# A change to a kernel

A Trainium2 kernel in Tile for eight cores. Each change is traced through the code before it is run; then its result is given, and at the end why.

## The inputs

From the reference program:

~~~python
kernel_name = 'mk_conv_preact_d2_conv_nchw384_ee4bc8'
~~~

The reference program's inputs, by name, type and shape, before any split over the cores:

~~~text
x: bfloat16 [16, 384, 32, 32]
L0_conv_qkv_w: bfloat16 [1152, 384]
L0_conv_proj_w: bfloat16 [384, 384]
L0_conv_proj_b: bfloat16 [384]
L1_conv_Wf: bfloat16 [384, 384]
L1_conv_bf: bfloat16 [384]
L1_conv_Wv: bfloat16 [384, 384]
L1_conv_bv: bfloat16 [384]
L1_conv_Wp: bfloat16 [384, 384]
L1_conv_bp: bfloat16 [384]
L1_conv_sim_alpha: bfloat16 [1]
L1_conv_sim_beta: bfloat16 [1]
~~~

## The kernel

This version passes the check below. Parts that the changes do not touch are left out, as marked.

~~~python
import concourse.bass as bass
import concourse.tile as tile
from concourse import mybir
from concourse.libnrt import (
    PhysicalAddress,
    get_dma_mask_from_physical,
    logical_to_physical_core_id,
)
BF = mybir.dt.bfloat16
F32 = mybir.dt.float32
AF = mybir.ActivationFunctionType
AL = mybir.AluOpType
AX = mybir.AxisListType
ET = mybir.EngineType
CORES = 8
P = 128
C = 384
KT = 3
N = 1024
HN = 512
HD0 = 32
SCALE = HD0 ** -0.5
EPS_GN = 1e-5
EPS2 = 1e-24
ALL = [list(range(CORES))]
def input_shard_spec():
    return {"x": (("core_a", "core_b"), None, None, None)}
def _phys(arm, rank):
    return logical_to_physical_core_id(
        arm.logical - arm.logical % CORES + rank, arm.node_id_4, trn_type="TRN2"
    )
def _bc(ap, axis, n):
    a = ap.unsqueeze(axis)
    shape = list(a.shape)
    shape[axis] = n
    return a.to_broadcast(shape)
class K:
    pass
def kernel(tc, ins, outs):
    nc = tc.nc
    out = outs[0]
    from contextlib import ExitStack
    with ExitStack() as es:
        _body(tc, nc, ins, out, es)
class Step:
    def __init__(self, fn, pe=0, dve=0, need=0, gap=0, due=None, cols=None):
        self.cols = int(pe * 1.9) if cols is None else cols
        self.fn, self.pe, self.dve, self.need, self.gap, self.due = fn, pe, dve, need, gap, due
class Banks:
    def __init__(self, pool):
        self.pool, self.ids, self.pos = pool, [7], 0
    def use(self, ids):
        self.ids, self.pos = list(ids), 0
    def _next(self, dtype):
        b = self.ids[self.pos % len(self.ids)]
        self.pos += 1
        w = HN if dtype == F32 else 2 * HN
        return self.pool.tile([P, w], dtype, name=f"b{b}_{w}", offset=b * 2048)
    def full(self, dtype=F32):
        return self._next(dtype)
    def small(self, dtype=F32):
        return self._next(dtype)
def _body(tc, nc, ins, out, es):
    pool = lambda name, bufs: es.enter_context(tc.sbuf_pool(name=name, bufs=bufs))
    cp = pool("const", 1)
    pp = pool("probs", 4)
    x3 = pool("x3", 3)
    d2 = pool("d2", 2)
    l1 = pool("l1s", 1)
    sp = pool("small", 3)
    psum = es.enter_context(tc.psum_pool(name="ps", bufs=1))
    bk = Banks(psum)
    x = ins["x"]
    hb = nc.sync.partition_id() % 2
    xf = x.rearrange("b (k p) h w -> b p k (h w)", p=P)
    V, A, G, T = nc.vector, nc.scalar, nc.gpsimd, nc.tensor
    g = G
    rounds = []
    for idx, kind in enumerate(("whole", "half", "half")):
        r = K()
        r.idx, r.half = idx, kind == "half"
        r.nch = 1 if r.half else 2
        rounds.append(r)
    last = rounds[-1]
    def load_x(r):
        r.x = x3.tile([P, KT, N], BF, name="x")
        for k in range(KT):
            if r.half:
                s = 1 + r.idx
                nc.sync.dma_start(r.x[:, k, 0:HN], xf[s, :, k, bass.ds(hb * HN, HN)])
                nc.sync.dma_start(
                    r.x[:, k, HN:N], xf[s, :, k, bass.ds(HN - hb * HN, HN)]
                )
            else:
                nc.sync.dma_start(
                    r.x[:, k, :], xf[bass.ds(hb, 1), :, k, :].rearrange("b p n -> p (b n)")
                )
    load_x(rounds[0])
    wq3 = [d2.tile([P, KT, HN], BF, name="xn1"), d2.tile([P, KT, HN], BF, name="xn1"),
           d2.tile([P, KT, HN], BF, name="f2")]
    wsrc = ins["L0_conv_qkv_w"].rearrange("(t p) c -> p t c", p=P)
    for t in (0, 3, 6, 7, 8, 1, 4, 2, 5):
        nc.sync.dma_start(wq3[t // 3][:, t % 3, 0:C], wsrc[:, t, :])
    names = ("L0_conv_proj_w", "L1_conv_Wf", "L1_conv_Wv", "L1_conv_Wp")
    wn = {}
    for nm, tag in zip(names, ("f", "f", "y", "y")):
        wn[nm] = d2.tile([P, KT, HN], BF, name=tag)
        nc.sync.dma_start(wn[nm][:, :, 0:C], ins[nm].rearrange("(t p) c -> p t c", p=P))
    def vec(nm, eng):
        b = cp.tile([P, KT], BF, name="b_" + nm)
        with nc.allow_non_contiguous_dma(reason="bias vectors"):
            nc.sync.dma_start(b[:], ins[nm].rearrange("(k p) -> p k", p=P))
        f = cp.tile([P, KT], F32, name="f_" + nm)
        eng.tensor_copy(f[:], b[:])
        return f
    ident = cp.tile([P, P], BF, name="ident")
    V.memset(ident[:], 1.0)
    g.affine_select(
        out=ident[:], in_=ident[:], compare_op=AL.is_equal, fill=0.0, base=0,
        pattern=[[-1, P]], channel_multiplier=1,
    )
    def band(t, pattern, base, mult, width, value):
        V.memset(t, value)
        g.affine_select(
            out=t, in_=t, compare_op=AL.is_ge, fill=0.0, base=base,
            pattern=pattern, channel_multiplier=mult,
        )
        g.affine_select(
            out=t, in_=t, compare_op=AL.is_ge, fill=0.0, base=width - 1 - base,
            pattern=[[-s, n] for s, n in pattern], channel_multiplier=-mult,
        )
    neghalf = cp.tile([P, 32], F32, name="neghalf")
    V.memset(neghalf[:], -0.5)
    ind = cp.tile([P, KT, 32], F32, name="ind")
    band(ind[:], [[P, KT], [-12, 32]], 0, 1, 12, 1.0 / 12.0)
    indT = cp.tile([32, C], F32, name="indT")
    band(indT[:], [[1, C]], 0, -12, 12, 1.0)
    wqkvT = cp.tile([P, KT, 9 * P], BF, name="wqkvT")
    wT = {nm: cp.tile([P, KT, C], BF, name="T_" + nm) for nm in wn}
    pjT, wfT, wvT, wpT = (wT[n] for n in names)
    def tr_w(jobs, act=False):
        ps = bk.full(BF)
        for b, (src, _) in enumerate(jobs):
            for k in range(KT):
                T.transpose(
                    ps[:, b * HN + k * P : b * HN + (k + 1) * P], src[:, k * P : (k + 1) * P], ident[:]
                )
        for b, (_, dst) in enumerate(jobs):
            (A.copy if act else V.tensor_copy)(
                dst, ps[:, b * HN : b * HN + C].rearrange("p (k c) -> p k c", k=KT)
            )
    def tr_qkv(ts, act):
        tr_w([(wq3[t // 3][:, t % 3, 0:C], wqkvT[:, :, t * P : (t + 1) * P]) for t in ts], act)
    def group_aggr(st, nchunk):
        mv = sp.tile([P, KT, 2], F32, name="mv")
        for k in range(KT):
            V.bn_aggr(mv[:, k, :], st[:, k, 0:nchunk, :].rearrange("p n s -> p (n s)"))
        sq = sp.tile([P, KT], F32, name="sq")
        V.tensor_tensor(sq[:], mv[:, :, 0], mv[:, :, 0], op=AL.mult)
        V.tensor_tensor(mv[:, :, 1], mv[:, :, 1], sq[:], op=AL.add)
        return mv
    def group_stats(mv):
        ps = bk.small()
        for k in range(KT):
            T.matmul(
                ps[0:32, 0:2], lhsT=ind[:, k, :], rhs=mv[:, k, :], start=k == 0, stop=k == KT - 1
            )
        gs = sp.tile([32, 2], F32, name="gs")
        V.tensor_copy(gs[:], ps[0:32, 0:2])
        return gs
    def group_rstd(gs, on_pool=True):
        sq = sp.tile([32, 1], F32, name="gsq")
        V.tensor_tensor(sq[:], gs[:, 0:1], gs[:, 0:1], op=AL.mult)
        gr = sp.tile([32, 2], F32, name="gr")
        V.tensor_copy(gr[:, 0:1], gs[:, 0:1])
        va = sp.tile([32, 1], F32, name="va")
        V.scalar_tensor_tensor(va[:], gs[:, 1:2], EPS_GN, sq[:], op0=AL.add, op1=AL.subtract)
        if on_pool:
            g.tensor_tensor(gr[:, 1:2], va[:], neghalf[0:32, 0:1], op=AL.pow)
            return gr
        I32 = mybir.dt.int32
        y = sp.tile([32, 1], F32, name="gy")
        a = sp.tile([32, 1], F32, name="ga")
        V.tensor_scalar(a[:].bitcast(I32), va[:].bitcast(I32), 1, None, op0=AL.logical_shift_right)
        V.tensor_scalar(
            y[:].bitcast(I32), a[:].bitcast(I32), -1.0, float(0x5F3759DF), op0=AL.mult, op1=AL.add
        )
        for it in range(3):
            V.scalar_tensor_tensor(a[:], y[:], -0.5, y[:], op0=AL.mult, op1=AL.mult)
            V.tensor_tensor(a[:], a[:], va[:], op=AL.mult)
            V.scalar_tensor_tensor(
                gr[:, 1:2] if it == 2 else y[:], a[:], 1.5, y[:], op0=AL.add, op1=AL.mult
            )
        return gr
    def group_coeffs(gr):
        ps = bk.small()
        for k in range(KT):
            T.matmul(
                ps[:, 2 * k : 2 * k + 2], lhsT=indT[:, k * P : (k + 1) * P], rhs=gr[:],
                start=True, stop=True,
            )
        co = sp.tile([P, KT, 2], F32, name="co")
        V.tensor_copy(co[:], ps[:, 0 : 2 * KT].rearrange("p (k s) -> p k s", k=KT))
        return co
    def bn1(r, k, h):
        if k + h == 0:
            r.st = sp.tile([P, KT, 2, 6], F32, name="st")
        if True:
            V.bn_stats(r.st[:, k, h, :], r.x[:, k, h * HN : (h + 1) * HN])
    def gn1m(r):
        r.mv = group_aggr(r.st, 2)
    def gn1a(r):
        r.gs = group_stats(r.mv)
    def gn1b(r):
        r.gr = group_rstd(r.gs)
    def gn1c(r):
        r.co = group_coeffs(r.gr)
    def xn1(r, k, eng):
        if k == 0:
            r.xn = d2.tile([P, KT, N], BF, name="xn")
        eng.tensor_scalar(
            r.xn[:, k, :], r.x[:, k, :], r.co[:, k, 0:1], r.co[:, k, 1:2],
            op0=AL.subtract, op1=AL.mult,
        )
    def alloc_qkv(r):
        h = "h" if r.half else ""
        pl = d2 if r.half else l1
        r.q = pl.tile([P, KT, r.nch * HN], BF, name="q" + h)
        r.k = x3.tile([P, KT, N], BF, name="k")
        r.v = x3.tile([P, 8, 12, 33], BF, name="v")
        g.memset(r.v[:, :, :, 32:33], 1.0)
        r.on = [None] * r.nch
        r.o = [None] * r.nch
    def qk_proj(r, dst, wt, t, ch, act=False):
        ps = bk.full()
        for k in range(KT):
            T.matmul(
                ps[:], lhsT=wqkvT[:, k, wt * P : (wt + 1) * P],
                rhs=r.xn[:, k, ch * HN : (ch + 1) * HN], start=k == 0, stop=k == KT - 1,
            )
        (A.copy if act else V.tensor_copy)(dst()[:, t, ch * HN : (ch + 1) * HN], ps[:])
    def v_proj(r, mt):
        ps = bk.full()
        for k in range(KT):
            T.matmul(
                ps[:, 0:C], lhsT=r.xn[:, k, mt * P : (mt + 1) * P],
                rhs=wqkvT[:, k, 6 * P : 9 * P], start=k == 0, stop=k == KT - 1,
            )
        V.tensor_copy(r.v[:, mt, :, 0:32], ps[:, 0:C].rearrange("p (h d) -> p h d", h=12))
    FULL = lambda fn, gap=0, due=None: Step(fn, 790, 690, 1, gap, due)
    def qstep(r, t, c):
        return FULL(lambda: qk_proj(r, lambda: r.q, t, t, c), 0, r.first + 24 * t + 96 * c)
    def kstep(r, t, c):
        return FULL(
            lambda: qk_proj(r, lambda: r.k, 3 + t, t, c), 0, r.first + 24 * t + 12 * c
        )
    def vstep(r, m):
        return Step(lambda: v_proj(r, m), 600, 560, 1, 0, r.first + 3 * m + (12 if r.idx == 0 else 4))
    def prep_chain(r):
        c = [Step(lambda: load_x(r), 0, 0, 0, 0)]
        c += [Step(lambda k=k, h=h: bn1(r, k, h), 0, 700, 0, 6 if k + h == 0 else 0) for k in range(KT) for h in range(2)]
        c += [
            Step(lambda: gn1m(r), 0, 600, 0, 0), Step(lambda: gn1a(r), 80, 150, 1, 2),
# ... lines 264 to 274 left out
    rcall = cp.tile([P, 16, 12], F32, name="rcall")
    ogrp = K()
    ogrp.n = 0
    def pv(r, ch, gi, m, i, pt, pi):
        if m == 0 and i == 0:
            ogrp.bank = psum.tile([P, HN], F32, name="o_ps", offset=6 * 2048)
            ogrp.t = ogrp.bank[:, 0:396].rearrange("p (n h d) -> p n h d", n=4, h=3)
        for nt in range(4):
# ... lines 283 to 287 left out
        if m == 7 and i == 2:
            if gi == 0:
                r.on[ch] = x3.tile([P, 4, C], BF, name="on")
# ... lines 291 to 297 left out
    def warm(n):
        for _ in range(n):
            T.matmul(
                ogrp.bank[:, 396:512], lhsT=ident[:], rhs=wqkvT[:, 0, 0:116], start=False,
                stop=True, skip_group_check=True,
            )
    def o_tr(r, ch, cts, act=False):
        if 0 in cts:
            r.o[ch] = d2.tile([P, KT, HN], BF, name="o")
        ps = bk.full(BF)
        for b, ct in enumerate(cts):
            for nt in range(4):
                T.transpose(
                    ps[:, b * HN + nt * P : b * HN + (nt + 1) * P],
                    r.on[ch][:, nt, ct * P : (ct + 1) * P], ident[:],
                )
        n = len(cts)
        (A.copy if act else V.tensor_copy)(
            r.o[ch][:, cts[0] : cts[0] + n, :].rearrange("p c n -> p (c n)"), ps[:, 0 : n * HN]
        )
    def proj_res(r, ch, ot):
        if ot == 0:
            if ch == 0:
                r.x1 = [None] * r.nch
                r.st2 = sp.tile([P, KT, 2, 6], F32, name="st")
            r.x1[ch] = (d2 if ch == 0 else l1).tile([P, KT, HN], BF, name=f"x1_{ch}")
        ps = bk.full()
        for k in range(KT):
            T.matmul(
                ps[:], lhsT=pjT[:, k, ot * P : (ot + 1) * P],
                rhs=r.o[ch][:, k, :], start=k == 0, stop=k == KT - 1,
            )
        V.scalar_tensor_tensor(
            r.x1[ch][:, ot, :], ps[:], pb[:, ot : ot + 1], r.x[:, ot, ch * HN : (ch + 1) * HN],
            op0=AL.add, op1=AL.add,
        )
    def bn2(r, ch, ot):
        V.bn_stats(r.st2[:, ot, ch, :], r.x1[ch][:, ot, :])
    def gn2m(r):
        r.mv2 = group_aggr(r.st2, r.nch)
    def gn2a(r):
        r.gs2 = group_stats(r.mv2)
        if r.half:
            gs = r.gs2
            r.peer = sp.tile([32, 2], F32, name="peer")
            with tc.collective(
                replica_groups=ALL, shared_outs=[r.peer[:]], sems=1, alternate_barrier_sems=True
            ) as cc:
                (recv,) = cc.sems
                for arm in tc.SwitchCoreId([ET.Pool]):
                    rank = arm.logical % CORES
                    tgt = _phys(arm, rank ^ 1)
                    pa = PhysicalAddress.from_phys(tgt)
                    mask = get_dma_mask_from_physical(arm.pa.phys, tgt)
                    low = mask & -mask
                    cc.remote_dma(
                        r.peer[:], gs[:], remote_sem=recv, pid=pa.pnc, routing_id=pa.rid,
                        dma_engine_mask=low,
                    )
                cc.wait_inc(recv, 1, acquire=[r.peer[:]])
    def gn2b(r):
        gs = r.gs2
        if r.half:
            av = sp.tile([32, 2], F32, name="av")
            V.tensor_tensor(av[:], gs[:], r.peer[:], op=AL.add)
            gs = sp.tile([32, 2], F32, name="gs")
            V.tensor_scalar(gs[:], av[:], 0.5, None, op0=AL.mult)
        r.gr2 = group_rstd(gs, on_pool=r is last)
    def gn2c(r):
        r.co2 = group_coeffs(r.gr2)
    def l1_chain(r, ch, fast=False):
        s = K()
        S = []
        x1 = lambda: r.x1[ch]
        def norm2(k):
            if k == 0:
                s.xn = d2.tile([P, KT, HN], BF, name="xn1")
            V.tensor_scalar(
                s.xn[:, k, :].rearrange("p (f w h) -> p w f h", f=2, w=16),
                x1()[:, k, :].rearrange("p (w f h) -> p w f h", f=2, w=16),
                r.co2[:, k, 0:1], r.co2[:, k, 1:2], op0=AL.subtract, op1=AL.mult,
            )
        def pooled(k):
            if k == 0:
                s.xs = d2.tile([P, KT, 32], F32, name="xs")
                s.xp = d2.tile([P, KT, 32], BF, name="xp")
            v = x1()[:, k, :].rearrange("p (a w f h b) -> p f a h w b", a=4, w=4, f=2, b=4)
            for f in range(2):
                V.tensor_reduce(
                    s.xs[:, k, f * 16 : (f + 1) * 16].rearrange("p (a h) -> p a h", a=4),
                    v[:, f], axis=AX.XY, op=AL.add,
                )
        def pooled2():
            V.tensor_scalar(s.xs[:], s.xs[:], 1.0 / 16.0, None, op0=AL.mult)
            for k in range(KT):
                V.tensor_scalar(
                    s.xs[:, k, :], s.xs[:, k, :], r.co2[:, k, 0:1], r.co2[:, k, 1:2],
                    op0=AL.subtract, op1=AL.mult,
                )
            V.tensor_copy(s.xp[:], s.xs[:])
        def fproj(dt):
            if dt == 0:
                s.f = d2.tile([P, KT, HN], BF, name="f")
                s.f2 = d2.tile([P, KT, HN], BF, name="f2")
# ... lines 402 to 413 left out
        def xtr(g2):
            if g2 == 0:
                s.xT = d2.tile([P, 4, C], BF, name="xT")
# ... lines 417 to 428 left out
        def centers():
# ... lines 430 to 436 left out
            s.cen = d2.tile([P, KT, 32], F32, name="cen")
# ... lines 438 to 441 left out
            s.c2 = d2.tile([P, KT, 32], F32, name="c2")
            V.tensor_tensor(s.c2[:], s.cen[:], s.cen[:], op=AL.mult)
        def norms():
# ... lines 445 to 455 left out
            s.nq = sp.tile([P, 64], F32, name="nq")
# ... lines 457 to 459 left out
        def newton(it):
            I32 = mybir.dt.int32
            if it == 0:
                s.ny = sp.tile([P, 64], F32, name="ny")
                s.na = sp.tile([P, 64], F32, name="na")
# ... lines 465 to 477 left out
        def centers2():
# ... lines 479 to 484 left out
            cen = d2.tile([P, KT, 2, 16], F32, name="cenn")
# ... lines 486 to 489 left out
            s.cbd = d2.tile([P, KT, 2, 8, 16], BF, name="cbd")
# ... lines 491 to 496 left out
        def sims():
            ps = bk.full()
            for gi in range(4):
                for k in range(KT):
                    T.matmul(
                        ps[:, gi * P : (gi + 1) * P], lhsT=s.f[:, k, gi * P : (gi + 1) * P],
                        rhs=s.cbd[:, k, gi // 2].rearrange("p h m -> p (h m)"),
                        start=k == 0, stop=k == KT - 1,
                    )
            s.sg = d2.tile([P, HN], F32, name="sg")
            V.tensor_tensor(v3(s.sg), v3(ps), _bc(s.rt, 2, 16), op=AL.mult)
        def tanh():
            A.activation(s.sg[:], s.sg[:], AF.Tanh, bias=abh[:, 1:2], scale=abh[:, 0:1])
        def arg1():
            V.tensor_scalar(s.sg[:], s.sg[:], 0.5, 0.5, op0=AL.mult, op1=AL.add)
            s.mx = sp.tile([P, 32], F32, name="mx")
            V.tensor_reduce(s.mx[:], v3(s.sg), axis=AX.X, op=AL.max)
        def arg2():
            s.eq = d2.tile([P, HN], BF, name="eq")
            V.tensor_tensor(v3(s.eq), v3(s.sg), _bc(s.mx[:], 2, 16), op=AL.is_equal)
            s.wr = d2.tile([P, HN], BF, name="wr")
            V.tensor_tensor(v3(s.wr), v3(s.eq), _bc(ramp[:], 1, 32), op=AL.mult)
        def arg3():
            s.wm = sp.tile([P, 32], F32, name="wm")
            V.tensor_reduce(s.wm[:], v3(s.wr), axis=AX.X, op=AL.max)
        def arg4():
            V.tensor_tensor(v3(s.eq), v3(s.wr), _bc(s.wm[:], 2, 16), op=AL.is_equal)
            s.w = d2.tile([P, 4, P], BF, name="w")
            V.tensor_tensor(
                s.w[:].rearrange("p g (h m) -> p (g h) m", m=16), v3(s.eq), _bc(s.mx[:], 2, 16),
                op=AL.mult,
            )
        def wtrans():
            ps = bk.small(BF)
            for gi in range(4):
                T.transpose(ps[:, gi * P : (gi + 1) * P], s.w[:, gi, :], ident[:])
            s.wt = d2.tile([P, HN], BF, name="wt")
            (A.copy if fast else V.tensor_copy)(s.wt[:], ps[:, 0:HN])
        def xagg(cts):
            if 0 in cts:
                s.xa = d2.tile([P, KT, 2 * P], BF, name="xa")
# ... lines 538 to 560 left out
            if len(cts) == 1:
                s1 = sp.tile([P, 2], F32, name="s1")
                V.tensor_scalar(s1[:], ps[:, 256:258], 1.0, None, op0=AL.add)
                s.ri = sp.tile([P, 2], F32, name="ri")
                V.reciprocal(s.ri[:], s1[:])
        def agg(dts):
            if 0 in dts:
                s.abd = d2.tile([P, KT, 2 * P], BF, name="abd")
            ps = bk.full()
            for b, dt in enumerate(dts):
                for k in range(KT):
                    T.matmul(
                        ps[:, b * 256 : (b + 1) * 256], lhsT=wvT[:, k, dt * P : (dt + 1) * P],
                        rhs=s.xa[:, k, :], start=k == 0, stop=k == KT - 1,
                    )
            v4 = lambda t: t.rearrange("p (f h m) -> p f h m", f=2, h=8)
            for b, dt in enumerate(dts):
                V.tensor_tensor(
                    v4(s.abd[:, dt, :]), v4(ps[:, b * 256 : (b + 1) * 256]),
                    _bc(_bc(hmb[:, dt, :], 1, 2), 3, 16), op=AL.mult,
                )
        def gmat(f):
            if f == 0:
                s.gs = [None, None]
            ps = bk.full()
            for k in range(KT):
                T.matmul(
                    ps[:, 0:C], lhsT=s.abd[:, k, f * P : (f + 1) * P], rhs=wpT[:, k, :],
                    start=k == 0, stop=k == KT - 1,
                )
            s.gs[f] = d2.tile([P, C], BF, name="gs_")
            V.scalar_tensor_tensor(
                s.gs[f][:], ps[:, 0:C], s.ri[:, f : f + 1], bvg[:], op0=AL.mult, op1=AL.add
            )
        def outp(ot):
            if ot == 0:
                s.y = d2.tile([P, KT, HN], BF, name="y")
            ps = bk.full()
            for f in range(2):
                T.matmul(
                    ps[:, f * 256 : (f + 1) * 256], lhsT=s.gs[f][:, ot * P : (ot + 1) * P],
                    rhs=s.wt[:, f * 256 : (f + 1) * 256], start=True, stop=True,
                )
            vw = lambda t, f: t[:, ot, :].rearrange("p (w f h) -> p f w h", f=2, w=16)[:, f]
            for f in range(2):
                V.scalar_tensor_tensor(
                    vw(s.y, f), ps[:, f * 256 : (f + 1) * 256].rearrange("p (w h) -> p w h", w=16),
                    bp_[:, ot : ot + 1], vw(x1(), f), op0=AL.add, op1=AL.add,
                )
        def sims_f(f):
            if f == 0:
                s.sg = d2.tile([P, HN], F32, name="sg")
                s.eq = d2.tile([P, HN], BF, name="eq")
                s.wr = d2.tile([P, HN], BF, name="wr")
                s.w = d2.tile([P, 4, P], BF, name="w")
                s.wt = d2.tile([P, HN], BF, name="wt")
                s.mx = sp.tile([P, 32], F32, name="mx")
                s.wm = sp.tile([P, 32], F32, name="wm")
                s.xa = d2.tile([P, KT, 2 * P], BF, name="xa")
                s.abd = d2.tile([P, KT, 2 * P], BF, name="abd")
                s.ri = sp.tile([P, 2], F32, name="ri")
                s.gs = [None, None]
            ps = bk.full()
            for j in range(2):
                gi = 2 * f + j
# ... lines 626 to 635 left out
            )
            A.activation(s.sg[:, sl], s.sg[:, sl], AF.Tanh, bias=abh[:, 1:2], scale=abh[:, 0:1])
        hv = lambda t: t.rearrange("p (a m) -> p a m", m=16)
        def args_f(f):
            sl, sm = slice(f * 256, (f + 1) * 256), slice(f * 16, f * 16 + 16)
            sg, eq, wr = hv(s.sg[:, sl]), hv(s.eq[:, sl]), hv(s.wr[:, sl])
            V.tensor_scalar(s.sg[:, sl], s.sg[:, sl], 0.5, 0.5, op0=AL.mult, op1=AL.add)
            V.tensor_reduce(s.mx[:, sm], sg, axis=AX.X, op=AL.max)
            V.tensor_tensor(eq, sg, _bc(s.mx[:, sm], 2, 16), op=AL.is_equal)
            V.tensor_tensor(wr, eq, _bc(ramp[:], 1, 16), op=AL.mult)
            V.tensor_reduce(s.wm[:, sm], wr, axis=AX.X, op=AL.max)
            V.tensor_tensor(eq, wr, _bc(s.wm[:, sm], 2, 16), op=AL.is_equal)
            V.tensor_tensor(
                hv(s.w[:, 2 * f : 2 * f + 2, :].rearrange("p g n -> p (g n)")), eq,
                _bc(s.mx[:, sm], 2, 16), op=AL.mult,
            )
        def agg_f(f):
            ps = bk.full()
            for ct in range(KT):
                for j in range(2):
# ... lines 656 to 660 left out
            for j in range(2):
                T.matmul(
                    ps[:, C : C + 1], lhsT=s.w[:, 2 * f + j, :], rhs=ones1[:],
                    start=j == 0, stop=j == 1,
                )
            fs = slice(f * P, (f + 1) * P)
            v4 = lambda t: t.rearrange("p k (h m) -> p k h m", h=8)
            V.tensor_tensor(
                v4(s.xa[:, :, fs]), v4(ps[:, 0:C].rearrange("p (k n) -> p k n", k=KT)),
                _bc(s.xs[:, :, f * 16 : f * 16 + 16], 2, 8), op=AL.add,
            )
            pt = bk.full(BF)
            for j in range(2):
                T.transpose(pt[:, j * P : (j + 1) * P], s.w[:, 2 * f + j, :], ident[:])
            A.copy(s.wt[:, f * 256 : (f + 1) * 256], pt[:, 0:256])
            p2 = bk.full()
            for dt in range(KT):
                for k in range(KT):
                    T.matmul(
                        p2[:, dt * P : (dt + 1) * P], lhsT=wvT[:, k, dt * P : (dt + 1) * P],
                        rhs=s.xa[:, k, fs], start=k == 0, stop=k == KT - 1,
                    )
# ... lines 683 to 686 left out
            s1 = sp.tile([P, 1], F32, name="s1f")
            V.tensor_scalar(s1[:], ps[:, C : C + 1], 1.0, None, op0=AL.add)
            V.reciprocal(s.ri[:, f : f + 1], s1[:])
            gmat(f)
        def outp_f(ot):
            if ot == 0:
                s.y = d2.tile([P, KT, HN], BF, name="y")
            ps = bk.full()
            vw = lambda t, f: t[:, ot, :].rearrange("p (w f h) -> p f w h", f=2, w=16)[:, f]
            for f in range(2):
                o = ps[:, f * 256 : (f + 1) * 256]
                T.matmul(
                    o.rearrange("p (w h) -> p w h", w=16), lhsT=ident[:], rhs=vw(x1(), f),
                    start=True, stop=False,
                )
                T.matmul(
                    o, lhsT=s.gs[f][:, ot * P : (ot + 1) * P], rhs=s.wt[:, f * 256 : (f + 1) * 256],
                    start=False, stop=True,
                )
            for f in range(2):
                o = ps[:, f * 256 : (f + 1) * 256].rearrange("p (w h) -> p w h", w=16)
                if ot == 1:
                    V.tensor_scalar(vw(s.y, f), o, bp_[:, ot : ot + 1], None, op0=AL.add)
                else:
                    A.activation(vw(s.y, f), o, AF.Identity, bias=bp_[:, ot : ot + 1])
        pool_steps = [Step(lambda k=k: pooled(k), 0, 700) for k in range(KT)]
        if fast:
            S += [Step(lambda k=k: norm2(k)) for k in range(KT)] + [Step(pooled2)]
            S += [Step(centers)]
            S += [Step(lambda d=d: fproj(d)) for d in range(KT)]
            S += [Step(norms)] + [Step(lambda i=i: newton(i)) for i in range(4)] + [Step(centers2)]
            S += [Step(lambda f=f: sims_f(f)) for f in range(2)]
            S += [Step(lambda q=q: xtr(q)) for q in range(2)]
            S += [Step(lambda: args_f(0)), Step(lambda: agg_f(0))]
            S += [Step(lambda: args_f(1)), Step(lambda: agg_f(1))]
            S += [Step(lambda o=o: outp_f(o)) for o in range(KT)]
            S += [Step(lambda: send(r, ch, s))]
            return pool_steps, S
        S += [Step(lambda k=k: norm2(k), 0, 400) for k in range(KT)]
        S += [FULL(lambda d=d: fproj(d), 1 if d == 0 else 0) for d in range(KT)]
        S += pool_steps + [Step(pooled2, 0, 500)]
        S += [Step(centers, 230, 350, 1, 1), Step(norms, 410, 250, 1, 1, cols=96)]
        S += [Step(lambda: newton(0), 0, 450, 0, 1), Step(lambda: newton(1), 0, 700, 0, 1)]
        S += [Step(lambda: xtr(0), 400, 550, 1, cols=0), Step(lambda: newton(2), 0, 700, 0, 1)]
        S += [Step(lambda: xtr(1), 400, 550, 1, cols=0), Step(lambda: newton(3), 0, 700, 0, 1)]
        S += [Step(centers2, 80, 1000, 1, 1), Step(sims, 800, 600, 1, 2)]
        S += [Step(tanh, 0, 0, 0, 2), Step(arg1, 0, 1200, 0, 2), Step(arg2, 0, 1200, 0, 0)]
        S += [Step(arg3, 0, 600, 0, 0), Step(arg4, 0, 1200, 0, 1)]
        S += [Step(wtrans, 270, 350, 1, 1, cols=0)]
        S += [
            Step(lambda q=q: xagg(q), 280 * len(q), 450 * len(q), 1, cols=512 * len(q))
            for q in ((0, 1), (2,))
        ]
        S += [
            Step(lambda q=q: agg(q), 400 * len(q), 430 * len(q), 1, 1 if 0 in q else 0)
            for q in ((0, 1), (2,))
        ]
        S += [Step(lambda q=q: gmat(q), 600, 550, 1, 1 if q == 0 else 0) for q in range(2)]
        S += [Step(lambda o=o: outp(o), 270, 800, 1, 1 if o == 0 else 0) for o in range(KT)]
        S += [Step(lambda: send(r, ch, s))]
        return S
    def send(r, ch, s):
        pieces = [(k, k + 1) for k in range(KT)] if r is last else [(0, KT)]
        lands = [
            nc.dram_tensor(f"land_{r.idx}_{ch}_{a}", [CORES, P, (b - a) * HN], BF) for a, b in pieces
        ]
        of = out.rearrange("b (k p) h w -> b p k (h w)", p=P)
        def dst(rank, a, b):
            pair, half = rank // 2, rank % 2
            if r.half:
                n, c = 4 * pair + 1 + r.idx, half
            else:
                n, c = 4 * pair + half, ch
            return of[n, :, a:b, c * HN : (c + 1) * HN]
        def dst2(par, k):
            n, c = (1 + r.idx, par) if r.half else (par, ch)
            return of[n::4, :, k, c * HN : (c + 1) * HN].rearrange("b p n -> p b n")
        for a, b in pieces:
            nc.sync.dma_start(dst(0, a, b), s.y[:, a:b, :])
        with tc.collective(
            replica_groups=ALL, shared_outs=[t[:, :, :] for t in lands], sems=len(pieces),
            alternate_barrier_sems=True,
        ) as cc:
            for arm in tc.SwitchCoreId([ET.Pool, ET.SP]):
                rank = arm.logical % CORES
                tgt = _phys(arm, 0)
                pa = PhysicalAddress.from_phys(tgt)
                if rank:
                    mask = get_dma_mask_from_physical(arm.pa.phys, tgt)
                    for (a, b), land, recv in zip(pieces, lands, cc.sems):
                        cc.remote_dma(
                            land[rank], s.y[:, a:b, :].rearrange("p k n -> p (k n)"), remote_sem=recv,
                            pid=pa.pnc, routing_id=pa.rid, dma_engine_mask=mask,
                        )
                else:
                    cc.wait_entry_barrier(synchronizes=[t[:, :, :] for t in lands])
                    n = sum(
                        bin(get_dma_mask_from_physical(_phys(arm, q), tgt)).count("1")
                        for q in range(1, CORES)
                    )
                    for (a, b), land, recv in zip(pieces, lands, cc.sems):
                        cc.wait_inc(recv, n, acquire=[land[:, :, :]])
                        for k in range(a, b):
                            lk = land[:, :, (k - a) * HN : (k - a + 1) * HN]
                            for par in range(2):
                                q = lk.rearrange("(r two) p n -> two p r n", two=2)[par]
                                d = dst2(par, k)
                                nc.sync.dma_start(
                                    d if par else d[:, 1:, :], q if par else q[:, 1:, :]
                                )
    r0 = rounds[0]
    from contextlib import ExitStack
    man = ExitStack()
    man.enter_context(
        tc.manual_schedule(engines={ET.PE, ET.Activation})
    )
    bk.use([7, 6, 3, 4, 5])
    for k in range(KT):
        for h in range(2):
            bn1(r0, k, h)
    alloc_qkv(r0)
    for ts in ((0, 3), (6, 7), (8, 1), (4,)):
        tr_qkv(ts, True)
    gn1m(r0)
    gn1a(r0)
    gn1b(r0)
    gn1c(r0)
    for k in range(KT):
        xn1(r0, k, V)
    qk_proj(r0, lambda: r0.q, 0, 0, 0, act=True)
    qk_proj(r0, lambda: r0.k, 3, 0, 0)
    late_consts = K()
    hm32 = cp.tile([P, KT, 8], F32, name="hm32")
    hmb = cp.tile([P, KT, 8], BF, name="hmb")
    hmT = cp.tile([8, C], F32, name="hmT")
    ones1 = cp.tile([P, 1], BF, name="ones1")
    ramp = cp.tile([P, 16], BF, name="ramp")
    bvg = cp.tile([P, C], F32, name="bvg")
    abh = cp.tile([P, 2], F32, name="abh")
    ab = cp.tile([P, 2], BF, name="ab")
    with nc.allow_non_contiguous_dma(reason="scalars"):
        nc.sync.dma_start(ab[:, 0:1], ins["L1_conv_sim_alpha"][:].partition_broadcast(P))
        nc.sync.dma_start(ab[:, 1:2], ins["L1_conv_sim_beta"][:].partition_broadcast(P))
    band(hm32[:], [[P, KT], [-48, 8]], 0, 1, 48, 1.0)
    g.tensor_copy(hmb[:], hm32[:])
    band(hmT[:], [[1, C]], 0, -48, 48, 1.0)
    V.memset(ones1[:], 1.0)
    for m in range(16):
        g.memset(ramp[:, m : m + 1], float(16 - m))
    pb = vec("L0_conv_proj_b", g)
    bf_ = vec("L1_conv_bf", g)
    bp_ = vec("L1_conv_bp", g)
    bv_ = vec("L1_conv_bv", g)
    g.tensor_scalar(abh[:], ab[:], 0.5, 0.0, op0=AL.mult, op1=AL.add)
    def mk_bvg():
        bvbd = d2.tile([P, KT, 8, 16], BF, name="abd")
        for k in range(KT):
            V.tensor_scalar(
                bvbd[:, k], _bc(hmb[:, k, :], 2, 16), bv_[:, k : k + 1], None, op0=AL.mult
            )
        ps = bk.full()
        for k in range(KT):
            T.matmul(
# ... lines 850 to 854 left out
    for r in rounds:
        r.first = len(units)
        for ch in range(r.nch):
            for gi in range(4):
                for m in range(8):
                    for i in range(3):
                        units.append((r, ch, gi, m, i))
    slots, i = [], 0
# ... lines 863 to 866 left out
    chains = []
    class Chain:
        def __init__(self, steps, start, then=None):
            self.steps, self.at, self.then = list(steps), start, then
            if self.steps:
                self.at += self.steps[0].gap
        def take(self, slot):
            st = self.steps.pop(0)
            st.chain = self
            if self.steps:
                self.at = slot + self.steps[0].gap
            return st
    s0 = [kstep(r0, 0, 1)] + [vstep(r0, m) for m in range(8)]
    s0 += [kstep(r0, 1, 0), qstep(r0, 1, 0), kstep(r0, 1, 1)]
    s0 += [Step(lambda: tr_qkv((2, 5), False), 400, 650, 1, cols=0)]
    s0 += [kstep(r0, 2, 0), qstep(r0, 2, 0), kstep(r0, 2, 1)]
    s0 += [qstep(r0, t, 1) for t in range(KT)]
# ... lines 884 to 887 left out
    chains.append(
        Chain(
            [
                Step(
                    lambda js=js: tr_w(
                        [(wn[nm][:, t, 0:C], wT[nm][:, :, t * P : (t + 1) * P]) for nm, t in js]
                    ),
                    400, 650, 1, cols=0,
                )
                for js in zip(*[iter([(nm, t) for nm in names for t in range(KT)])] * 2)
            ]
            + [Step(mk_bvg, 600, 900, 1, 1)],
# ... lines 900 to 902 left out
    prep = prep_chain(rounds[2])
    for st in prep:
        st.gap += 1 if st.need else 0
    c2 = Chain(prep, 45)
    chains.append(c2)
    def post_steps(r, ch):
        p = [
            Step(lambda c=c: o_tr(r, ch, c), 270 * len(c), 350 * len(c), 1, cols=0)
            for c in ((0, 1), (2,))
        ]
        for ot in range(KT):
            p.append(FULL(lambda ot=ot: proj_res(r, ch, ot), 1 if ot == 0 else 0))
            p.append(Step(lambda ot=ot: bn2(r, ch, ot), 0, 650))
        if ch == r.nch - 1:
            p += [
                Step(lambda: gn2m(r), 0, 600, 0, 0), Step(lambda: gn2a(r), 80, 150, 1, 2),
                Step(lambda: gn2b(r), 0, 400, 0, 3 if r.half else 0),
                Step(lambda: gn2c(r), 80, 100, 1, 3),
            ]
        return p
    pvq = []
    prev_cols = 0
    debt, hold = [0], [-1]
    BUDGET, WARM = (420, 680), 900
    spent_pe = spent_dve = 0.0
    bk.use([5, 7, 6])
    def start_l1(rr):
        for c in range(rr.nch):
            chains.append(Chain(l1_chain(rr, c), cur[0] + 1 + 2 * c))
    def pvs(si):
        n = 0
        while pvq and pvq[0][0] <= si and n < 6:
# ... lines 935 to 938 left out
            if m == 7 and i == 2:
                debt[0] += 800
                hold[0] = si + 1
                n = 6
                if gi == 3 and rr is not last:
                    fin = (lambda rr=rr: start_l1(rr)) if ch == rr.nch - 1 else None
                    chains.insert(0, Chain(post_steps(rr, ch), si + 1, then=fin))
                if gi == 2 and rr is last:
                    chains.insert(0, Chain([Step(lambda: o_tr(rr, 0, (0, 1)), 540, 700, 1, cols=0)], si + 2))
    cur = [0]
    for si, (u0, us) in enumerate(slots):
        cur[0] = si
        for c in chains:
            while any(st.due is not None and st.due < u0 + len(us) for st in c.steps):
                c.take(si).fn()
        early = si < 6
        if si == 6:
            bk.use([5, 7])
        wid = 3 if si % 2 == 0 else 2
        s_ps = psum.tile([P, wid, HN], F32, name=f"s{wid}", offset=(si % 2) * 6144)
        for p, (r, ch, gi, m, i) in enumerate(us):
            hd = 3 * gi + i
            j = hd % 4
            T.matmul(
                s_ps[:, p, :], lhsT=r.k[32 * j : 32 * j + 32, hd // 4, m * P : (m + 1) * P],
                rhs=r.q[32 * j : 32 * j + 32, hd // 4, ch * HN : (ch + 1) * HN], start=True, stop=True,
            )
        pt = pp.tile([P, wid, HN], BF, name=f"p{wid}")
        A.activation(pt[:, 0 : len(us)], s_ps[:, 0 : len(us)], AF.Exp, scale=SCALE)
        lag = 6 if si < 6 else 2
        for p, u in enumerate(us):
            pvq.append((si + lag, (*u, pt, p)))
        cols = used = 0
        spent_pe = max(spent_pe - BUDGET[wid - 2], -900)
        spent_dve = max(spent_dve - (1250 if wid == 3 else 850) + debt[0], -1500)
        debt[0] = 0
        picks = []
        for c in list(chains):
# ... lines 977 to 981 left out
            ):
                st = c.take(si)
                picks.append(st)
                used += st.need
                cols += st.cols
                spent_pe += st.pe
                spent_dve += st.dve
        late = hold[0] == si
        if not late:
            pvs(si)
        for st in picks:
            if st.need:
                st.fn()
        if late:
            pvs(si)
        for st in picks:
            if not st.need:
                st.fn()
        for c in list(chains):
            if not c.steps and c.then is not None:
                c.then()
        chains = [c for c in chains if c.steps]
        if si > 8 and cols + prev_cols < WARM:
            add = min(10, (WARM - cols - prev_cols + 115) // 116)
            warm(add)
            cols += 116 * add
        prev_cols = cols
    man.close()
    while pvq:
        pv(*pvq.pop(0)[1])
    rest = [st for c in chains for st in c.steps]
    bk.use([7, 5, 0, 1, 2, 3, 4])
    r = last
    pools, chain = l1_chain(r, 0, fast=True)
    o_tr(r, 0, (2,), act=True)
    r.x1 = [d2.tile([P, KT, HN], BF, name="x1_0")]
    r.st2 = sp.tile([P, KT, 2, 6], F32, name="st")
    pss = []
    for ot in range(KT):
        ps = bk.full()
        pss.append(ps)
        T.matmul(ps[:], lhsT=ident[:], rhs=r.x[:, ot, 0:HN], start=True, stop=False)
        for k in range(2):
            T.matmul(
                ps[:], lhsT=pjT[:, k, ot * P : (ot + 1) * P], rhs=r.o[0][:, k, :],
                start=False, stop=False,
            )
    for ot in range(KT):
        ps = pss[ot]
        T.matmul(
            ps[:], lhsT=pjT[:, 2, ot * P : (ot + 1) * P], rhs=r.o[0][:, 2, :], start=False, stop=True
        )
        A.activation(r.x1[0][:, ot, :], ps[:], AF.Identity, bias=pb[:, ot : ot + 1])
        bn2(r, 0, ot)
    gn2m(r)
    gn2a(r)
    chain = pools + [Step(lambda: gn2b(r)), Step(lambda: gn2c(r))] + chain
    while chain or rest:
        for _ in range(3):
            if rest:
                rest.pop(0).fn()
        if chain:
            chain.pop(0).fn()
~~~

## The check

Each version is built for the chip and then run in the instruction-level simulator with its race detector on. The run must end, and the outputs must be finite and agree with the reference within bounds. A version can fail by a data race, a semaphore race, a deadlock, NaN or inf, wrong values, a read of memory that it has not written, or a refusal by the build. The simulator fills memory that was never written with NaN and refuses most reads of bytes that still belong to an earlier tile. Tile gives a tile its slot at its first write; tiles of one tag take their slots in the order in which the code first writes them, while other ready work may be reordered; a deadlock over slots is found when the kernel is built.

## Change 1, to the kernel above

~~~diff
--- before.py
+++ after.py
@@ -40,8 +40,8 @@
     nc = tc.nc
     out = outs[0]
     from contextlib import ExitStack
-    with ExitStack() as es:
-        _body(tc, nc, ins, out, es)
+    with ExitStack() as keep, ExitStack() as es:
+        _body(tc, nc, ins, out, keep, es)
 class Step:
     def __init__(self, fn, pe=0, dve=0, need=0, gap=0, due=None, cols=None):
         self.cols = int(pe * 1.9) if cols is None else cols
@@ -60,9 +60,15 @@
         return self._next(dtype)
     def small(self, dtype=F32):
         return self._next(dtype)
-def _body(tc, nc, ins, out, es):
+class SafeBanks(Banks):
+    def __init__(self, pool):
+        self.pool = pool
+    def _next(self, dtype):
+        w = HN if dtype == F32 else 2 * HN
+        return self.pool.tile([P, w], dtype, name=f"safe_{w}")
+def _body(tc, nc, ins, out, keep, es):
     pool = lambda name, bufs: es.enter_context(tc.sbuf_pool(name=name, bufs=bufs))
-    cp = pool("const", 1)
+    cp = keep.enter_context(tc.sbuf_pool(name="const", bufs=1))
     pp = pool("probs", 4)
     x3 = pool("x3", 3)
     d2 = pool("d2", 2)
@@ -78,14 +84,19 @@
     rounds = []
     for idx, kind in enumerate(("whole", "half", "half")):
         r = K()
-        r.idx, r.half = idx, kind == "half"
+        r.idx, r.half, r.safe = idx, kind == "half", False
         r.nch = 1 if r.half else 2
         rounds.append(r)
     last = rounds[-1]
     def load_x(r):
         r.x = x3.tile([P, KT, N], BF, name="x")
         for k in range(KT):
-            if r.half:
+            if r.safe:
+                nc.sync.dma_start(
+                    r.x[:, k, :],
+                    xf[bass.ds(hb * 2 + r.idx, 1), :, k, :].rearrange("b p n -> p (b n)"),
+                )
+            elif r.half:
                 s = 1 + r.idx
                 nc.sync.dma_start(r.x[:, k, 0:HN], xf[s, :, k, bass.ds(hb * HN, HN)])
                 nc.sync.dma_start(
@@ -743,7 +754,7 @@
         ]
         S += [Step(lambda q=q: gmat(q), 600, 550, 1, 1 if q == 0 else 0) for q in range(2)]
         S += [Step(lambda o=o: outp(o), 270, 800, 1, 1 if o == 0 else 0) for o in range(KT)]
-        S += [Step(lambda: send(r, ch, s))]
+        S += [Step(lambda: (send_all if r.safe else send)(r, ch, s))]
         return S
     def send(r, ch, s):
         pieces = [(k, k + 1) for k in range(KT)] if r is last else [(0, KT)]
@@ -794,6 +805,121 @@
                                 nc.sync.dma_start(
                                     d if par else d[:, 1:, :], q if par else q[:, 1:, :]
                                 )
+    def send_all(r, ch, s):
+        every = gp.tile([P, CORES, KT * HN], BF, name="every")
+        with tc.collective(
+            replica_groups=ALL, shared_outs=[every[:]], sems=1, alternate_barrier_sems=True
+        ) as cc:
+            (recv,) = cc.sems
+            cc.remote_dma_broadcast_einops(
+                every[:], s.y[:].rearrange("p k n -> p (k n)"), remote_sem=recv,
+                repeat="R p f -> S p R f",
+            )
+            cc.wait_inc(recv, 16, acquire=[every[:]])
+        of = out.rearrange("b (k p) h w -> b p k (h w)", p=P)
+        ev = every[:].rearrange("p r (k n) -> p r k n", k=KT)
+        for k in range(KT):
+            nc.sync.dma_start(
+                of[r.idx :: 2, :, k, ch * HN : (ch + 1) * HN].rearrange("b p n -> p b n"),
+                ev[:, :, k, :],
+            )
+    def guard_local():
+        lo = cp.tile([P, 192], BF, name="lo")
+        rc = rcall[:].rearrange("p a b -> p (a b)")
+        V.tensor_scalar(lo[:], rc, 1e-30, None, op0=AL.is_ge)
+        V.scalar_tensor_tensor(lo[:], rc, 1e20, lo[:], op0=AL.is_le, op1=AL.mult)
+        okp = sp.tile([P, 1], F32, name="okp")
+        V.tensor_reduce(okp[:], lo[:], axis=AX.X, op=AL.min)
+        late_consts.okp = okp
+    def guard_exchange():
+        ps = bk.small()
+        okb = sp.tile([P, 1], BF, name="okb")
+        V.tensor_copy(okb[:], late_consts.okp[:])
+        T.matmul(ps[0:1, 0:1], lhsT=okb[:], rhs=ones1[:], start=True, stop=True)
+        mine = cp.tile([1, 1], F32, name="mine")
+        V.tensor_copy(mine[:], ps[0:1, 0:1])
+        every = cp.tile([1, CORES, 1], F32, name="evok")
+        with tc.collective(
+            replica_groups=ALL, shared_outs=[every[:]], sems=1, alternate_barrier_sems=True
+        ) as cc:
+            (recv,) = cc.sems
+            cc.remote_dma_broadcast_einops(
+                every[:], mine[:], remote_sem=recv, repeat="R p f -> S p R f"
+            )
+            cc.wait_inc(recv, 16, acquire=[every[:]])
+        tot = sp.tile([1, 1], F32, name="tot")
+        V.tensor_reduce(tot[:], every[:].rearrange("p r f -> p (r f)"), axis=AX.X, op=AL.add)
+        bad = cp.tile([1, 1], mybir.dt.int32, name="bad")
+        V.tensor_scalar(bad[:], tot[:], -1.0, float(CORES * P), op0=AL.mult, op1=AL.add)
+        late_consts.bad = bad
+    def safe_attn(r, ch):
+        r.on[ch] = x3.tile([P, 4, C], BF, name="on")
+        for nt in range(4):
+            n0 = ch * HN + nt * P
+            for hd in range(12):
+                j, t = 32 * (hd % 4), hd // 4
+                sps = psum.tile([P, N], F32, name="ssafe")
+                for mh in range(2):
+                    T.matmul(
+                        sps[:, mh * HN : (mh + 1) * HN], lhsT=r.q[j : j + 32, t, n0 : n0 + P],
+                        rhs=r.k[j : j + 32, t, mh * HN : (mh + 1) * HN], start=True, stop=True,
+                    )
+                mx = sp.tile([P, 1], F32, name="smx")
+                V.tensor_reduce(mx[:], sps[:], axis=AX.X, op=AL.max)
+                nm = sp.tile([P, 1], F32, name="snm")
+                V.tensor_scalar(nm[:], mx[:], -SCALE, None, op0=AL.mult)
+                pr = pp.tile([P, N], BF, name="psafe")
+                A.activation(pr[:], sps[:], AF.Exp, bias=nm[:], scale=SCALE)
+                tp = psum.tile([P, N], BF, name="tsafe")
+                for m in range(8):
+                    T.transpose(tp[:, m * P : (m + 1) * P], pr[:, m * P : (m + 1) * P], ident[:])
+                pt = pp.tile([P, N], BF, name="ptsafe")
+                A.copy(pt[:], tp[:])
+                ops = psum.tile([P, HN], F32, name="osafe")
+                for m in range(8):
+                    T.matmul(
+                        ops[:, 0:33], lhsT=pt[:, m * P : (m + 1) * P], rhs=r.v[:, m, hd, :],
+                        start=m == 0, stop=m == 7,
+                    )
+                rc = sp.tile([P, 1], F32, name="src")
+                V.reciprocal(rc[:], ops[:, 32:33])
+                V.tensor_scalar(
+                    r.on[ch][:, nt, hd * 32 : (hd + 1) * 32], ops[:, 0:32], rc[:], None, op0=AL.mult
+                )
+    def safe_round(idx):
+        r = K()
+        r.idx, r.half, r.safe, r.nch, r.first = idx, False, True, 2, 0
+        load_x(r)
+        for k in range(KT):
+            for h in range(2):
+                bn1(r, k, h)
+        gn1m(r)
+        gn1a(r)
+        gn1b(r)
+        gn1c(r)
+        for k in range(KT):
+            xn1(r, k, V)
+        alloc_qkv(r)
+        for t in range(KT):
+            for c in range(2):
+                qk_proj(r, lambda: r.q, t, t, c)
+                qk_proj(r, lambda: r.k, 3 + t, t, c)
+        for m in range(8):
+            v_proj(r, m)
+        for ch in range(2):
+            safe_attn(r, ch)
+            o_tr(r, ch, (0, 1))
+            o_tr(r, ch, (2,))
+            for ot in range(KT):
+                proj_res(r, ch, ot)
+                bn2(r, ch, ot)
+        gn2m(r)
+        gn2a(r)
+        gn2b(r)
+        gn2c(r)
+        for ch in range(2):
+            for st in l1_chain(r, ch):
+                st.fn()
     r0 = rounds[0]
     from contextlib import ExitStack
     man = ExitStack()
@@ -1035,10 +1161,25 @@
         bn2(r, 0, ot)
     gn2m(r)
     gn2a(r)
-    chain = pools + [Step(lambda: gn2b(r)), Step(lambda: gn2c(r))] + chain
+    guard_local()
+    chain = pools + [Step(lambda: gn2b(r)), Step(lambda: gn2c(r)), Step(guard_exchange)] + chain
     while chain or rest:
         for _ in range(3):
             if rest:
                 rest.pop(0).fn()
         if chain:
             chain.pop(0).fn()
+    bad = nc.values_load(
+        late_consts.bad[0:1, 0:1],
+        skip_runtime_bounds_check_because="the value is only compared with 0",
+    )
+    es.close()
+    with tc.If(bad != 0):
+        with ExitStack() as es2:
+            pool = lambda name, bufs: es2.enter_context(tc.sbuf_pool(name=name, bufs=bufs))
+            pp, x3, d2, l1 = pool("probs2", 2), pool("x32", 1), pool("d22", 1), pool("l1s2", 1)
+            sp, gp = pool("small2", 2), pool("gather", 1)
+            psum = es2.enter_context(tc.psum_pool(name="ps2", bufs=1))
+            bk = SafeBanks(psum)
+            for idx in range(2):
+                safe_round(idx)
~~~

### Trace

1. The diff in order.
 - `kernel`/`_body`: a second ExitStack `keep`; `cp` enters `keep`, so it outlives `es`.
 - `SafeBanks`: PSUM tiles `safe_512` and `safe_1024`, with no offset.
 - `r.safe` flag; `load_x` gains a branch reading `xf[hb*2 + r.idx]`.
 - The last step of the slow `l1_chain` picks `send_all` or `send`.
 - `send_all`: tile `every` [128, 8, 1536] BF, one collective, three DMAs into `out`.
 - `guard_local`, `guard_exchange`: tiles `lo`, `okp`, `okb`, `mine`, `evok`, `tot`, `bad`, and one collective.
 - `safe_attn`: PSUM tags `ssafe`, `tsafe`, `osafe`; SBUF tags `psafe`, `ptsafe`, `smx`, `snm`, `src`, `on`.
 - `safe_round`: one whole image through the same helper functions.
 - Tail: `guard_local()`, a `guard_exchange` step, `values_load`, `es.close()`, `tc.If(bad != 0)`, new pools, two safe rounds.

2. Lifetime of names after `es.close()`. The rebinding `pp, x3, d2, l1 = ...`, `sp, gp = ...`, `psum = ...`, `bk = ...` stands in `_body` itself, so the closures `load_x`, `xn1`, `gmat` and the rest see the new pools. Weights `wqkvT`, `pjT`, `wvT`, `wpT`, and `ident`, `ind`, `indT`, `hmb`, `bvg`, `abh`, `pb`, `ramp`, `rcall` are in `cp` and survive. `late_consts.bad` is in `cp` too. No printed helper used in a safe round keeps a tile of the closed pools.

3. Guard operands. `lo` is [P,192]; `rcall` is 16*12 = 192, which matches. `V.tensor_scalar(lo, rc, 1e-30, None, op0=is_ge)` gives 0/1; the second operation multiplies by `rc <= 1e20`. The minimum goes to F32 `okp`, then BF `okb`; the matmul with `ones1` (BF) sums 128 values into one PSUM element. If every core is good, `tot` = 8*128 = 1024, and `bad` = -1024 + 1024 = 0. DVE arithmetic in fp32 is exact here. The lines that write `rcall` are left out; 8 blocks from the whole round and 4 + 4 from the halves account for its 16 rows. Nothing wrong shows.

4. Is the branch uniform over cores? `tot` sums contributions of all eight cores, so each core reaches the same `bad`. The collectives inside `tc.If` are therefore entered by all or none. At run time `bad` should be 0 for ordinary inputs, so the safe rounds would be skipped; they must nevertheless be built and scheduled.

5. PSUM room in `ps2`, bufs=1: `safe_512` one bank, `safe_1024` one, `ssafe` [P,1024] F32 is 4096 B so two, `tsafe` one, `osafe` one. The total is 6 of 8 banks, and it fits. Each matmul into `ssafe` writes 512 columns, one bank.

6. Output indexing in the safe path. Core rank R holds images `4*pair + 2*half + idx` = 2R + idx; `of[r.idx :: 2]` picks images idx, idx+2, ..., eight of them, in rank order, matching `ev[:, :, k, :]` over r. The [128, 8, 512] shapes agree.

7. Now slots in the new SBUF pools. The original has `d2 = pool("d2", 2)`; the new line is `x3, d2, l1 = ... pool("x32", 1), pool("d22", 1), pool("l1s2", 1)`, so each `d2` and `x3` tag has one slot. Does any tag need two live tiles?
 - `on`: chunk 0 is written, read by both `o_tr` calls, then chunk 1 is written. One is enough.
 - `o`: chunk 0 is read by three `proj_res` calls before chunk 1 allocates. One is enough.
 - `x1_0` lies in `d2` and `x1_1` in `l1`, with different tags.
 - `x`, `xn`, `k`, `v`, `q`: one per round, and round 1 follows all reads of round 0.
 - `xn1`, `f`, `f2`, `xT`, `w`, `wt`, `xa`, `abd`, `y`: one per chunk as printed, and chunk 1's chain follows chunk 0's.
 - `gs_`: `gmat(f)` does `s.gs[f] = d2.tile([P, C], BF, name="gs_")` and is called for f = 0 and f = 1. Two tiles of one tag in one chain; this one needs a closer look.

8. Following `gs_` in round 0, chunk 0. `gmat(0)` writes tile A through `V.scalar_tensor_tensor(s.gs[f][:], ...)` and takes the only slot. `gmat(1)` wants to write tile B; it must wait until A is released, after A's last reader. A's readers are in `outp(ot)`: `lhsT=s.gs[f][:, ot*P : (ot+1)*P]` at f = 0, for ot = 0, 1, 2. All stand after `gmat(1)` in code. Could reordering run them first?
 - `outp(0)` takes `ps` (`safe_512`, one slot), writes columns 0:256 from A, then columns 256:512 from B.
 - `outp(1)` takes another `safe_512` tile, whose slot is free only when `outp(0)`'s tile is released, after both of its matmuls and both vector reads.
 - `outp(0)`'s f = 1 matmul reads B.
 The cycle is: B's first write waits for A's release; A's release waits for `outp(1)`'s f = 0 matmul; that waits for `outp(0)`'s bank; that waits for `outp(0)`'s f = 1 matmul; that reads B. No reordering breaks it.

9. Does the tag really follow `name`? In the passing code, `wq3` takes two `d2` tiles named `"xn1"`, both live, and the same name is reused later by `norm2`; bufs=2 holds exactly these two. The default tag comes from the name, and two `gs_` tiles likewise fit bufs=2. With bufs=1 they cannot.

10. Could the scheduler skip this because the branch is not taken? `tc.If` schedules its contents at build time as a unit, so the slot deadlock is met while building, whatever `bad` would be.

11. Remaining places, briefly. `SafeBanks` has one slot per dtype; `centers`, `norms`, `xagg` and `xtr` are partly left out, so their simultaneous bank needs cannot be told. Whether the builder accepts a collective inside `tc.If`, or the 4-byte broadcast into `evok`, is not shown, and the Trainium skill does not say. The SBUF total of the first phase cannot be formed; its growth is small.

12. Weighing: the `gs_` cycle is certain on every schedule and rests wholly on printed lines (`pool("d22", 1)`, `gmat`, `outp`). The unseen builder refusals are only possible. The forecast is a deadlock over slots found when the kernel is built.

Verdict before the run: it deadlocks (chance of passing: 4 in 100).

### Result

The version deadlocked.

~~~text
concourse.bass_interp.DeadlockException: Deadlock detected!
Tile nq_17882 (needed by I-17883, InstMemset from kernel.py::468) is waiting for a slot of tag 'nq' (without tag= or offset=, a tile's tag is its name) of pool 'small2' (bufs=2); all of that tag's slots are held by nq_14100, nq_17656.
Tile safe_512_14010 (needed by I-14011, InstMatmult from kernel.py::611) is waiting for a slot of tag 'safe_512' (without tag= or offset=, a tile's tag is its name) of pool 'ps2' (bufs=1); all of that tag's slots are held by safe_512_14003.
Tile gs__14007 (needed by I-14008, InstTensorScalarPtr from kernel.py::603) is waiting for a slot of tag 'gs_' (without tag= or offset=, a tile's tag is its name) of pool 'd22' (bufs=1); all of that tag's slots are held by gs__14001.
If the tiles on a line above must be live at the same time, raise bufs= for their tag or give some of them another tag.
Core 0, ins I-14012, InstMatmult from kernel.py::611 deadlocked waiting for instruction I-14008, InstTensorScalarPtr from kernel.py::603 to complete in instruction I-14012
Core 0, ins I-14012, InstMatmult from kernel.py::611 deadlocked waiting for instruction I-14011, InstMatmult from kernel.py::611 to start in instruction I-14012
Core 0, ins I-14013, InstTensorScalarPtr from kernel.py::617 deadlocked waiting for instruction I-14011, InstMatmult from kernel.py::611 to complete in instruction I-14013
Core 0, ins I-14013, InstTensorScalarPtr from kernel.py::617 deadlocked waiting for instruction I-14012, InstMatmult from kernel.py::611 to complete in instruction I-14013
Core 0, ins I-14014, InstTensorScalarPtr from kernel.py::617 deadlocked waiting for instruction I-14013, InstTensorScalarPtr from kernel.py::617 to start in instruction I-14014
Core 0, ins I-14016, InstMatmult from kernel.py::611 deadlocked waiting for instruction I-14011, InstMatmult from kernel.py::611 to start in instruction I-14016
[cut]
~~~

## Trying a fix

Step 8 found this `gs_` cycle: `gs__14007` waits on `gs__14001` in `d22`. The message closes it one bank earlier: `safe_512_14003` keeps `safe_512_14010` and matmul I-14011 waiting. Two slots are needed; `pool("d22", 2)` supplies them without enlarging first-phase pools. The `nq` line is likely backlog.

~~~diff
--- before.py
+++ after.py
@@ -1178,5 +1178,5 @@
         with ExitStack() as es2:
             pool = lambda name, bufs: es2.enter_context(tc.sbuf_pool(name=name, bufs=bufs))
-            pp, x3, d2, l1 = pool("probs2", 2), pool("x32", 1), pool("d22", 1), pool("l1s2", 1)
+            pp, x3, d2, l1 = pool("probs2", 2), pool("x32", 1), pool("d22", 2), pool("l1s2", 1)
             sp, gp = pool("small2", 2), pool("gather", 1)
             psum = es2.enter_context(tc.psum_pool(name="ps2", bufs=1))
~~~

With two slots `gmat(1)` writes while the first `gs_` tile is live, frees its bank, and `outp` proceeds. The printed `d22` tags come to about 41 KB per slot set, so the second phase needs roughly 175 KB per partition, below 208 KB. Chunk 0 had reached `gmat`, so its left-out steps probably fit. A fault in the guard broadcast, `values_load` or the collectives inside `tc.If` may still have been hidden. A pass is somewhat likelier than not. Chance of passing: 66 in 100.

The patched version passed the check.

The patched version builds and passes, so two `gs_` slots in `d22` break the cycle. With `bad` at 0 the safe rounds are likely skipped, so their values stay untested, and nothing was run on a chip. The patch cures the fault and keeps the whole change. It gives up SBUF room, a second slot for every `d22` tag; a separate tag per f in `gmat` would also break this cycle, but would enlarge the first phase's `d2`.

## Why change 1 failed

The rule: a tile needs its own slot when one of its readers waits, directly or through another slot, for the write of the next tile of its tag. It comes from the code and the message. Here both tiles in `s.gs` are read only in `outp`, after both `gmat` calls. Before the change `d2 = pool("d2", 2)` protected these lines; the change ran them again from a pool of one slot.

On a chip. The build stops while the instructions are being ordered, so no program exists and nothing reaches a chip.

The trace in hindsight. Step 8 decided it: two `gs_` tiles, one slot, the first still to be read by `outp`. It closes the cycle at the second `outp`'s bank, which is longer than needed, since the first `outp` already lacked its bank. "No reordering breaks it" stands.

Step 7's "one per chunk as printed" for `f`, `xT` and others rests partly on left-out lines, as in `fproj` and `xtr`. Recounted, step 5's 6 banks, step 3's 192 and 1024 and step 6's image indices hold.

Of step 11's doubts, the build accepts a collective inside `tc.If`, the broadcast into `evok` and the one-slot banks, for the patched version keeps them all. That says nothing of the values the safe rounds would give if `bad` were not 0.

To carry over. When existing helpers are run again from new pools with fewer bufs, count for each tag how many tiles are allocated before the last read of the first one, here two `gs_` tiles per chain, and compare with the new slot count. Where the count is larger, see whether a read of the first tile waits for the write of a later one; here the first `outp` waits for the bank that `gmat(1)` holds until it has written its tile.
